# A change to a kernel

A Trainium2 kernel in raw Bass. Each change is traced through the code before it is run; then its result is given, and at the end why.

## The inputs

From the reference program:

~~~python
kernel_name = 'mk_gnn_resnorm_d2_gnn_r32_2c7373'
~~~

The reference program's inputs, by name, type and shape:

~~~text
x: float32 [3125, 256]
src: int32 [50000]
dst: int32 [50000]
edge_attr_3: float32 [50000, 3]
edge_weight: float32 [50000]
L0_gnn_Wn: float32 [3, 256, 256]
L0_gnn_bn: float32 [3, 256]
L0_gnn_Ws: float32 [3, 256, 256]
L0_gnn_bs: float32 [3, 256]
L1_gnn_W: float32 [256, 256]
L1_gnn_a_src: float32 [8, 32]
L1_gnn_a_dst: float32 [8, 32]
L1_gnn_edge_W: float32 [256, 3]
L1_gnn_edge_b: float32 [256]
L1_gnn_bias: float32 [256]
~~~

## The kernel

This version passes the check below. Parts that the changes do not touch are left out, as marked.

~~~python
from contextlib import ExitStack
import numpy as np
import concourse.bass as bass
from concourse import mybir
F32 = mybir.dt.float32
BF16 = mybir.dt.bfloat16
I32 = mybir.dt.int32
ALU = mybir.AluOpType
ACT = mybir.ActivationFunctionType
X = mybir.AxisListType.X
P = 128
SHIFT = 7
N = 3125
D = 256
E = 50000
HOPS = 3
HEADS = 8
HD = D // HEADS
EF = 3
NW = 26
HI = 32
USED = (N + P - 1) // P
EP = 125
EC = E // EP
U = 8
NC = 416
assert EP * EC == E and EC % U == 0 and NC % 16 == 0 and NC % U == 0 and NW % 2 == 0
assert NC >= (E + USED * (P - 1)) // P and NW * P >= N
# ... lines 29 to 34 stand in the diff
          debug=()):
    dbg = dict(debug)
    with ExitStack() as ctx:
        def sb(name, shape, dt=F32, where=ctx):
            return where.enter_context(nc.sbuf_tensor(name, shape, dt))
        def sem(name):
            return ctx.enter_context(nc.semaphore(name))
        def dram(name, shape):
            return nc.dram_tensor(name, shape, F32, kind="Internal").ap()
        rows_dram = [dram("rows_by_src", [P * NC, REC]), dram("rows_by_dst", [P * NC, REC])]
        h_dram = [dram("h_even", [NW * P, D]), dram("h_odd", [NW * P, D])]
        hh_dram = dram("gat_h", [NW * P, D])
        ss_dram = dram("gat_s_src", [NW * P, HEADS])
        edge_dram = dram("chunk_ends", [P, NB * 4])
        carry_dram = dram("chunk_carries", [HEADS, 16 * NB * 2])
        identf = sb("identf", [P, P])
        identb = sb("identb", [P, P], BF16)
# ... lines 52 to 81 stand in the diff
        table0 = sb("table0", [HI, P], F32, sort)
        table = sb("table", [HI, 2, P], F32, sort)
# ... lines 84 to 99 stand in the diff
        x0 = sb("x0", [P, NW, HX])
        stg = sb("stg", [P, 2, 2 * D])
        stgT = sb("stgT", [P, 2, 2 * D])
        elu = sb("elu", [P, 2, 2 * D])
        gath = sb("gath", [P, U, D])
# ... lines 105 to 113 stand in the diff
        sde = sb("sde", [P, NC, HEADS])
        alT = recs[0][:, 0:NC, :].rearrange("p (b c) k -> p b (c k)", b=NB)
        ends = sb("ends", [P, NB, 4])
        brk = acc[:, :, :].rearrange("p w d -> p (w d)")[:, 0:NB * (P + 1)]
        x0f = x0[:, :, :].rearrange("p w d -> p (w d)")
# ... lines 119 to 123 left out
        bank = [ctx.enter_context(nc.psum_tensor(f"bank{i}", [P, 512], F32)) for i in range(8)]
        s_const = sem("consts_made")
# ... lines 126 to 130 left out
        s_small = sem("small_weights_loaded")
        s_rec = sem("records_built")
# ... lines 133 to 137 left out
        s_hd = sem("histogram_step")
        s_cum = sem("window_starts_summed")
        s_base = sem("base_table_made")
# ... lines 141 to 145 left out
        s_tab = sem("table_copied")
        s_look = sem("table_read")
        s_upd = sem("table_updated")
        s_rank = sem("ranks_taken")
        s_eq = sem("rank_terms_ready")
        s_pos = sem("positions_ready")
        s_scat = [sem("records_scattered_even"), sem("records_scattered_odd")]
        s_leave = sem("records_leaving")
        s_idx = sem("indices_staged")
        s_back = sem("records_read_back")
# ... lines 156 to 163 stand in the diff
        s_oneh = sem("onehot_made")
        s_mm = sem("chunk_summed")
        s_add = sem("chunk_added")
# ... lines 167 to 172 left out
        s_new = sem("window_done")
        s_hst = sem("h_stored")
        s_ln = sem("layer_norm_step")
# ... lines 176 to 178 left out
        s_eaTs = sem("features_stored")
        s_lrow = sem("lo_broadcast")
        s_enc = sem("edge_encoded")
        s_relu = sem("encoding_clipped")
        s_hd_ = sem("h_dst_looked_up")
# ... lines 184 to 193 left out
        s_val = sem("values_scaled")
        s_vx = sem("exp_column_copied")
        s_out = sem("out_stored")
# ... lines 197 to 203 stand in the diff
        zero_tile = ohlo[:, 0:NC * REC * 2 // P, :].bitcast(F32).rearrange("p a b -> p (a b)")
        LN_STEPS = 6
        AL_ENDS = 6
        AL_CARRY = 17
        dotT = dot[:, :, :].rearrange("p (b c) h -> p b (c h)", b=NB)
# ... lines 209 to 212 left out
        def _(sp):
            sp.dma_start(src_i[0:EP, :], src.rearrange("(p c) -> p c", c=EC)).then_inc(s_in, 16)
            sp.dma_start(dst_i[0:EP, :], dst.rearrange("(p c) -> p c", c=EC)).then_inc(s_in, 16)
            sp.dma_start(w_in[0:EP, :], edge_weight.rearrange("(p c) -> p c", c=EC)).then_inc(s_in, 16)
            sp.dma_start(ea_in[0:EP, :, :], edge_attr.rearrange("(p c) k -> p c k", c=EC)).then_inc(s_in, 16)
            for m in range(2 * HOPS + 1):
                if m >= 1:
                    sp.wait_ge(s_wT_pe, m)
                mat = W if m == 2 * HOPS else (Wn, Ws)[m % 2][m // 2]
                sp.dma_start(wraw[:, :, :], mat.rearrange("(a p) k -> p a k", p=P)).then_inc(s_w, 16)
            for k in range(HOPS):
                sp.dma_start(bias2[0:1, k, :], bn[k:k + 1, :]).then_inc(s_small, 16)
                sp.dma_start(bias2[1:2, k, :], bs[k:k + 1, :]).then_inc(s_small, 16)
            with nc.allow_non_contiguous_dma(reason="three short columns"):
                sp.dma_start(ew4[0:EF, :], edge_W.rearrange("o k -> k o")).then_inc(s_small, 16)
            sp.dma_start(ew4[EF:EF + 1, :], edge_b.rearrange("(a o) -> a o", a=1)).then_inc(s_small, 16)
            for t, v in ((asrc_b, a_src.rearrange("(a h) d -> a (h d)", a=1)),
# ... lines 230 to 241 stand in the diff
            for t in (x0, hcur):
                sp.dma_start(t[:, 0:FULLW, 0:D], x[0:FULLW * P, :].rearrange("(w p) d -> p w d", p=P)).then_inc(s_x, 16)
                sp.dma_start(t[0:N - FULLW * P, FULLW, 0:D], x[FULLW * P:N, :]).then_inc(s_x, 16)
            for k in range(HOPS - 1):
                sp.wait_ge(s_new, NW * (k + 1))
                sp.dma_start(nodes(h_dram[k]), hcur[:, :, :]).then_inc(s_hst, 16)
            sp.wait_ge(s_new, NW * (HOPS + 1))
            sp.dma_start(nodes(hh_dram), x0[:, :, 0:D]).then_inc(s_hst, 16)
            sp.wait_ge(s_ln, LN_STEPS + 2)
            sp.dma_start(nodes(ss_dram), s_src[:, :, :]).then_inc(s_hst, 16)
            sp.wait_ge(s_al, AL_ENDS)
            sp.dma_start(edge_dram, ends[:, :, :].rearrange("p b k -> p (b k)")).then_inc(s_end, 16)
            sp.wait_ge(s_end, 16)
            sp.dma_start(eh[:, :, :, :].rearrange("h c b k -> h c (b k)"),
                         edge_dram.rearrange("(c h) k -> h c k", h=HEADS)).then_inc(s_end, 16)
            sp.wait_ge(s_al, AL_CARRY)
            sp.dma_start(carry_dram, eo[:, :, :, :].rearrange("h c b k -> h (c b k)")).then_inc(s_end, 16)
            sp.wait_ge(s_end, 48)
# ... lines 260 to 320 left out
        def _(pe):
# ... lines 322 to 331 left out
            for k in range(2):
                def count(t, start, stop):
# ... lines 334 to 342 left out
                count(0, True, False)
                with pe.Fori(1, groups - 1) as t:
                    count(t, False, False)
                count(groups - 1, False, True).then_inc(s_hist, 1)
                pe.wait_ge(s_hd, 10 * k + 4)
                pe.matmul(bank[1][0:HI, 0:1], triu[0:HI, 0:HI], small[:, 2:3], start=True, stop=True).then_inc(s_cum, 1)
                pe.wait_ge(s_hd, 10 * k + 9)
# ... lines 350 to 356 stand in the diff
                    q0 = (2 * (groups * k + t))
                    for s in range(2):
                        h = bank[3 + s][0:HI, :]
                        r = bank[5 + s]
                        if not first:
                            pe.wait_ge(s_hiTs, q0 + s - 1)
                            pe.wait_ge(s_rank, q0 + s - 1)
# ... lines 364 to 369 left out
                        for j in range(4):
                            i = pe.transpose(r[0:EP, j * EP:(j + 1) * EP],
                                             kst[0:EP, 4 * s + j:4 * s + j + 1].broadcast_to([EP, EP]),
                                             identf[0:EP, 0:EP])
                        i.then_inc(s_row, 1)
                    for j in range(U):
                        c = t * U + j
# ... lines 377 to 390 stand in the diff
            pe.wait_ge(s_rank, 4 * groups)
            def sum_chunks(k, t, first):
                for j in range(U):
# ... lines 394 to 396 left out
                    if not (first and j < 4):
# ... lines 398 to 400 left out
            def dense(k, t, first):
                parts = 4 if k < HOPS else 2
# ... lines 403 to 410 left out
                for s in range(2):
                    n = k * NW + 2 * t + s
                    pe.wait_ge(s_stTs, n + 1)
                    if not first:
                        pe.wait_ge(s_new, n - 1)
                    for q in range(parts):
# ... lines 417 to 425 stand in the diff
                    sum_chunks(k, t, False)
                dense(k, 0, k == 0)
                with pe.Fori(1, NW // 2) as t:
                    dense(k, t, False)
            dense(HOPS, 0, False)
# ... lines 431 to 465 stand in the diff
            pe.wait_ge(s_al, 4)
            for i in range(2 * NB):
# ... lines 468 to 470 left out
                pe.transpose(bank[i % 2][:, 0:P], a, identf[:, :]).then_inc(s_alT, 1)
            pe.wait_ge(s_ex, NB)
            for i in range(NB):
                if i >= 2:
                    pe.wait_ge(s_exs, i - 1)
                pe.transpose(bank[2 + i % 2][:, 0:P], alT[:, i, :], identf[:, :]).then_inc(s_exT, 1)
# ... lines 477 to 488 left out
        def _(act):
            for m in range(2 * HOPS + 1):
                act.wait_ge(s_wT_pe, m + 1)
                nc.scalar.copy(wT[:, m, :, :].rearrange("p a o -> p (a o)"), bank[m % 2][:, :]).then_inc(s_wT, 1)
            for k in range(2):
                act.wait_ge(s_seed, k + 1)
                nc.scalar.copy(table[:, 0, :], bank[2][0:HI, 0:P]).then_inc(s_tab, 1)
                def stage(c, j):
                    nc.scalar.copy(kst[0:EP, j:j + 4], key_f[0:EP, bass.ds(c, 4)]).then_inc(s_kst, 1)
                stage(0, 0)
                stage(4, 4)
                def step(t):
                    for j in range(U):
                        n = EC * k + t * U + j
                        if j % 4 == 0:
                            g = 2 * (groups * k + t) + j // 4
                            act.wait_ge(s_row, g + 1)
                            if k > 0 or not isinstance(t, int):
                                act.wait_ge(s_look, n - 4)
                            nc.scalar.copy(ohhiT[:, j:j + 4, :],
                                           bank[3 + j // 4][0:HI, 0:4 * EP].rearrange("p (a e) -> p a e", a=4)).then_inc(s_hiTs, 1)
                        if j % 4 == 2:
# ... lines 511 to 518 stand in the diff
            def dense(k, t):
                parts = 4 if k < HOPS else 2
                for s in range(2):
                    n = k * NW + 2 * t + s
                    act.wait_ge(s_stT, n + 1)
                    nc.scalar.copy(stgT[:, s, 0:parts * P], bank[4 + s][:, 0:parts * P]).then_inc(s_stTs, 1)
# ... lines 525 to 530 left out
            def stage_idx(p, t, h, first=False):
# ... lines 532 to 539 left out
                nc.scalar.copy(idx[:, 4 * h:4 * h + 4],
                               r[:, bass.ds(t * U + 4 * h, 4), col].bitcast(I32)).then_inc(s_idx, 1)
            act.wait_ge(s_back, 32)
            act.wait_ge(s_lo7, 2)
            for k in range(HOPS + 1):
# ... lines 545 to 550 left out
                with act.Fori(0, NW // 2) as t:
                    dense(k, t)
                if k == HOPS - 1:
                    act.wait_ge(s_ln, 4)
# ... lines 555 to 561 stand in the diff
            stage_idx(HOPS, 0, 1, True)
            def score(t):
                for j in range(U):
# ... lines 565 to 571 stand in the diff
                        stage_recs((t + 1) * U + j - 3, j - 3)
                        stage_idx(HOPS, t + 1, j // 4)
                    act.wait_ge(s_enc, n + 1)
                    if not (isinstance(t, int) and j < 2):
                        act.wait_ge(s_dot, n - 1)
                    nc.scalar.activation(encr[:, j % 2, :], bank[4 + j % 2][:, 0:D], ACT.Relu).then_inc(s_relu, 1)
                    act.wait_ge(s_hd_, n + 1)
                    act.nop(nofuse=True)
                    nc.scalar.copy(sde[:, bass.ds(n, 1), :].rearrange("p c h -> p (c h)"),
                                   bank[6 + j % 2][:, D:HX]).then_inc(s_sde, 1)
# ... lines 582 to 584 left out
            for i in range(2 * NB):
                act.wait_ge(s_alT, i + 1)
                nc.scalar.copy((alT if i < NB else dotT)[:, i % NB, :], bank[i % 2][:, 0:P]).then_inc(s_alTs, 1)
# ... lines 588 to 609 left out
            act.wait_ge(s_ln, LN_STEPS + 4 + 2 + 4)
            nc.scalar.activation(stat[:, :, 2], stat[:, :, 1], ACT.Sqrt).then_inc(s_sq, 1)
        @block.vector
        def _(dve):
# ... lines 614 to 616 left out
            v.tensor_copy(iota_f[:, :], iota_i[:, :]).then_inc(s_const, 1)
            v.tensor_copy(iota_b[:, :], iota_i[:, 0:P]).then_inc(s_const, 1)
# ... lines 619 to 624 stand in the diff
            v.tensor_copy(rec_i[0:EP, :, 1], dst_i[0:EP, :]).then_inc(s_rec, 1)
            v.tensor_copy(rec[0:EP, :, 2], w_in[0:EP, :]).then_inc(s_rec, 1)
# ... lines 627 to 637 stand in the diff
                dve.wait_ge(s_keys, 5 * k + 2)
                v.tensor_copy(lo_f[0:EP, :], lo_i[0:EP, :]).then_inc(s_keys, 1)
                dve.wait_ge(s_keys, 5 * k + 3)
                v.tensor_scalar(lo_i[0:EP, :], key[0:EP, :], SHIFT, None, ALU.logical_shift_right).then_inc(s_keys, 1)
                dve.wait_ge(s_keys, 5 * k + 4)
                v.tensor_copy(hi_f[0:EP, :], lo_i[0:EP, :]).then_inc(s_keys, 1)
                dve.wait_ge(s_keys, 5 * k + 5)
# ... lines 645 to 650 stand in the diff
                        i = v.tensor_scalar(ohlo[0:EP, bass.ds(c, 1), :].rearrange("p c k -> p (c k)"),
                                            iota_b[0:EP, :], lo_f[0:EP, bass.ds(c, 1)], None, ALU.is_equal)
# ... lines 653 to 655 left out
                v.tensor_copy(hist[:, :], bank[0][0:HI, 0:P]).then_inc(s_hd, 1)
                dve.wait_ge(s_hd, q + 1)
                v.tensor_reduce(small[:, 0:1], hist[:, :], X, ALU.add).then_inc(s_hd, 1)
                dve.wait_ge(s_hd, q + 2)
                v.tensor_scalar(small_i[:, 0:1], small[:, 0:1], float(P - 1), None, ALU.add).then_inc(s_hd, 1)
# ... lines 661 to 667 stand in the diff
                dve.wait_ge(s_hd, q + 5)
                v.tensor_scalar(small[:, 4:5], small[:, 3:4], float(P), None, ALU.mult).then_inc(s_hd, 1)
                dve.wait_ge(s_hd, q + 6)
                v.tensor_tensor_scan(table0[:, :], ones[0:HI, :], hist[:, :], small[:, 4:5], ALU.mult,
                                     ALU.add).then_inc(s_hd, 1)
                dve.wait_ge(s_hd, q + 7)
# ... lines 674 to 698 stand in the diff
                    dve.wait_ge(s_d, 3 * g + 1)
                    v.tensor_scalar(pos_i[0:EP, 1, :], pos_i[0:EP, 0, :], P - 1, None,
# ... lines 701 to 704 left out
                    if not first:
                        dve.wait_ge(s_scat[h], 16 * U * (groups // 2 * k + pair))
                    v.tensor_copy(leaving[0:EP, h, :, :], rec[0:EP, bass.ds(t * U, U), :]).then_inc(s_leave, 1)
                    v.scalar_tensor_tensor(out=place[0:EP, h, :], in0=pos_i[0:EP, 1, :], scalar=float(NC),
                                           in1=pos_i[0:EP, 2, :], op0=ALU.mult, op1=ALU.add).then_inc(s_pos, 1)
# ... lines 710 to 714 left out
            def los(k):
                dve.wait_ge(s_back, 32)
                ri = recs[k][:, 0:NC, :].bitcast(I32)
# ... lines 718 to 739 stand in the diff
                    cold = isinstance(t, int) and k == 0
                    m = n if k < HOPS else n + NC
                    if not (cold and j < 4):
                        dve.wait_ge(s_mm, n - 3)
                    if k < HOPS:
                        v.tensor_scalar(onehot[:, j % 4, :], iota_f[:, 0:P], lo_s[:, bass.ds(c, 1)],
                                        recs[0][:, bass.ds(c, 1), 2], ALU.is_equal, ALU.mult).then_inc(s_oneh, 1)
                    else:
                        v.tensor_scalar(onehot[:, j % 4, :], iota_f[:, 0:P], lo_s[:, bass.ds(c, 1)], None,
                                        ALU.is_equal).then_inc(s_oneh, 1)
                        dve.wait_ge(s_g[j], 16 * (turn(k) * (NC // U) + t + 1))
                        v.tensor_tensor(val[:, j % 4, 0:D].rearrange("p (h d) -> p h d", h=HEADS),
# ... lines 752 to 765 stand in the diff
                parts = 2 if k < HOPS else 1
                for s in range(2):
                    w = 2 * t + s
                    n = k * NW + w
                    if not first:
# ... lines 771 to 802 left out
            def layer_norm(q, r):
# ... lines 804 to 812 left out
                v.tensor_tensor(sq, hcur[:, :, :], hcur[:, :, :], ALU.mult).then_inc(s_d, 1)
                dve.wait_ge(s_d, r + 2)
                v.tensor_reduce(var, sq, X, ALU.add).then_inc(s_ln, 1)
                dve.wait_ge(s_ln, q + 3)
                v.tensor_scalar(var, var, 1.0 / D, EPS, ALU.mult, ALU.add).then_inc(s_ln, 1)
                dve.wait_ge(s_sq, 1 if q == 0 else 2)
                v.reciprocal(inv, root).then_inc(s_ln, 1)
                dve.wait_ge(s_ln, q + 5)
                v.tensor_tensor(hcur[:, :, :], hcur[:, :, :], inv.unsqueeze(2).broadcast_to([P, NW, D]),
                                ALU.mult).then_inc(s_ln, 1)
                dve.wait_ge(s_ln, q + 6)
            dve.wait_ge(s_x, 64)
            for k in range(HOPS):
                if k:
                    dve.wait_ge(s_hst, 16 * k)
                v.memset(acc[:, :, :], 0.0).then_inc(s_clr, 1)
                dve.wait_ge(s_clr, k + 1)
# ... lines 830 to 837 stand in the diff
                    dense(k, t, False)
            dve.wait_ge(s_new, HOPS * NW)
            R = 3 * 2 * groups + HOPS * NW
# ... lines 841 to 843 left out
            with dve.Fori(1, NW // 2) as t:
                dense(HOPS, t, False)
            dve.wait_ge(s_new, (HOPS + 1) * NW)
            h4 = x0[:, :, 0:D]
            pr = acc[:, :, 0:D]
            for i, (a, o) in enumerate(((asrc_b, s_src[:, :, :]), (adst_b, x0[:, :, D:HX]))):
                for w in range(2):
                    half = slice(w * NW // 2, (w + 1) * NW // 2)
                    v.tensor_tensor(pr[:, half, :], h4[:, half, :],
                                    a[:, :].unsqueeze(1).broadcast_to([P, NW // 2, D]), ALU.mult).then_inc(s_d, 1)
                    R += 1
                    dve.wait_ge(s_d, R)
                    for ww in range(w * NW // 2, (w + 1) * NW // 2):
                        ins = v.tensor_reduce(o[:, ww, :], pr[:, ww, :].rearrange("p (h d) -> p h d", h=HEADS),
                                              X, ALU.add)
# ... lines 859 to 865 stand in the diff
                    dve.wait_ge(s_lrow, n + 1)
# ... lines 867 to 873 stand in the diff
            def take_dot(n, j):
                dve.wait_ge(s_relu, n + 1)
                dve.wait_ge(s_sde, n + 1)
                v.tensor_tensor(prod[:, j % 2, :], encr[:, j % 2, :], bank[6 + j % 2][:, 0:D],
                                ALU.mult).then_inc(s_em, 1)
                dve.wait_ge(s_em, (HOPS - 1) * NW + n + 1)
                v.tensor_reduce(dot[:, bass.ds(n, 1), :].rearrange("p c h -> p (c h)"),
                                prod[:, j % 2, :].rearrange("p (h d) -> p h d", h=HEADS), X, ALU.add).then_inc(s_dot, 1)
# ... lines 882 to 888 left out
            al, do, sd = (z[:, :, :].rearrange("p c h -> p (c h)") for z in (s_sb, dot, sde))
            v.tensor_tensor(al, al, sd, ALU.add).then_inc(s_al, 1)
            dve.wait_ge(s_al, 1)
# ... lines 892 to 900 stand in the diff
            dve.wait_ge(s_alTs, 2 * NB)
            K = dotT
            v.memset(brk, 0.0).then_inc(s_lo, 1)
            dve.wait_ge(s_lo, 11)
            v.tensor_tensor(brk3[:, :, 1:P], K[:, :, 1:P], K[:, :, 0:P - 1], ALU.not_equal).then_inc(s_lo, 1)
            dve.wait_ge(s_lo, 12)
            v.tensor_scalar(brk, brk, -BIG, None, ALU.mult).then_inc(s_lo, 1)
            dve.wait_ge(s_lo, 13)
            for b in range(NB):
                ins = v.tensor_tensor_scan(sdeT[:, b, :], brk3[:, b, 0:P], alT[:, b, :], -BIG, ALU.add, ALU.max)
            ins.then_inc(s_lo, 1)
            dve.wait_ge(s_lo, 14)
            v.tensor_copy(ends[:, :, 0], sdeT[:, :, P - 1]).then_inc(s_lo, 1)
            v.tensor_copy(ends[:, :, 2], K[:, :, 0]).then_inc(s_lo, 1)
            v.tensor_copy(ends[:, :, 3], K[:, :, P - 1]).then_inc(s_lo, 1)
            dve.wait_ge(s_lo, 17)
# ... lines 917 to 953 left out
            v.tensor_tensor(p_[:, 0:NC - 1], k0[:, 0:NC - 1], sing[:, 1:NC], ALU.add).then_inc(s_x0z, 1)
            v.tensor_scalar(p_[:, NC - 1:NC], k0[:, NC - 1:NC], 1.0, None, ALU.mult).then_inc(s_x0z, 1)
# ... lines 956 to 962 left out
            ins.then_inc(s_lo, 1)
            dve.wait_ge(s_lo, 18)
            for b in range(NB):
                ins = v.tensor_tensor_scan(dotT[:, b, ::-1], brk3[:, b, 1:P + 1][:, ::-1], sdeT[:, b, ::-1],
                                           cin[:, b, 1:2], ALU.add, ALU.max)
            ins.then_inc(s_lo, 1)
            dve.wait_ge(s_lo, 19)
            for b in range(NB):
                v.tensor_tensor(alT[:, b, :], alT[:, b, :], dotT[:, b, :], ALU.subtract).then_inc(s_mx, 1)
# ... lines 972 to 983 stand in the diff
            dve.wait_ge(s_exs, NB)
# ... lines 985 to 992 stand in the diff
            dve.wait_ge(s_ln, q + 1)
            v.reciprocal(s_src[:, :, :], x0[:, :, D:HX]).then_inc(s_ln, 1)
            dve.wait_ge(s_ln, q + 2)
            for w in range(NW):
                ins = v.tensor_tensor(acc[:, w, 0:D].rearrange("p (h d) -> p h d", h=HEADS),
                                      acc[:, w, 0:D].rearrange("p (h d) -> p h d", h=HEADS),
                                      s_src[:, w, :].unsqueeze(2).broadcast_to([P, HEADS, HD]), ALU.mult)
# ... lines 1000 to 1002 left out
            v.tensor_tensor(acc[:, :, 0:D], acc[:, :, 0:D], bias_b[:, :].unsqueeze(1).broadcast_to([P, NW, D]),
                            ALU.add).then_inc(s_d, 1)
            R += 1
            dve.wait_ge(s_d, R)
            v.tensor_tensor(hcur[:, :, :], hcur[:, :, :], acc[:, :, 0:D], ALU.add).then_inc(s_d, 1)
# ... lines 1008 to 1012 left out
def kernel(**inputs):
# ... lines 1014 to 1017 left out
    for name in _INS:
        a = np.ascontiguousarray(inputs[name])
        arrays[f"in_{name}"] = a
        args.append(nc.dram_tensor(f"in_{name}", a.shape, mybir.dt.from_np(a.dtype), kind="ExternalInput").ap())
# ... lines 1022 to 1025 left out
~~~

## The check

Each version is built for the chip and then run in the instruction-level simulator with its race detector on. The run must end, and the outputs must be finite and agree with the reference within bounds. A version can fail by a data race, a semaphore race, a deadlock, NaN or inf, wrong values, a read of memory that it has not written, or a refusal by the build. The simulator fills memory that was never written with NaN and refuses most reads of bytes that still belong to an earlier tile.

## Change 1, to the kernel above

~~~diff
--- before.py
+++ after.py
@@ -29,6 +29,7 @@
 REC = 8
 HX = D + HEADS
 NB = NC // 16
+LAG = 2
 BIG = 1.0e38
 EPS = 1e-5
 def build(nc, x, src, dst, edge_attr, edge_weight, Wn, bn, Ws, bs, W, a_src, a_dst, edge_W, edge_b, bias, out,
@@ -52,30 +53,43 @@
         tri = sb("tri", [P, P])
         triu = sb("triu", [P, P])
         ones = sb("ones", [P, P])
-        iota_i = sb("iota_i", [P, NC], I32)
         iota_f = sb("iota_f", [P, NC])
         iota_b = sb("iota_b", [P, P], BF16)
         lane_i = sb("lane_i", [P, 1], I32)
         lane_f = sb("lane_f", [P, 1])
-        win = [sb("win_src", [1, NC], I32), sb("win_dst", [1, NC], I32)]
+        win_late = [sb(f"win_{key}_late", [1, NC + U], I32) for key in ("src", "dst")]
+        win_now = sb("win_dst_now", [1, NC], I32)
         wT = sb("wT", [P, 2 * HOPS + 1, 2, D])
-        bias2 = sb("bias2", [2, HOPS, D])
-        ew4 = sb("ew4", [4, D])
+        bias6 = sb("bias6", [6, HOPS, D], BF16)
+        ew36 = sb("ew36", [36, D], BF16)
+        onesb = sb("onesb", [6, P], BF16)
         asrc_b = sb("asrc_b", [P, D])
         adst_b = sb("adst_b", [P, D])
         bias_b = sb("bias_b", [P, D])
         sort = ExitStack()
         src_i = sb("src_i", [P, EC], I32, sort)
         dst_i = sb("dst_i", [P, EC], I32, sort)
-        w_in = sb("w_in", [P, EC], F32, sort)
-        ea_in = sb("ea_in", [P, EC, EF], F32, sort)
+        loads = sb("loads", [P, EC * (1 + EF)], F32, sort)
+        w_in = loads[:, 0:EC]
+        ea_in = loads[:, EC:].rearrange("p (c k) -> p c k", k=EF)
+        TERMS = 2 * EP + P
+        assert 4 * TERMS <= EC * (1 + EF)
+        terms = loads[:, 0:4 * TERMS].rearrange("p (c n) -> p c n", c=4)
         rec = sb("rec", [P, EC, REC], F32, sort)
         key_f = sb("key_f", [P, EC + U], F32, sort)
+        earlier = sb("earlier", [P, 2 * EP], F32, sort)
         kst = sb("kst", [P, U], F32, sort)
         lo_i = sb("lo_i", [P, EC], I32, sort)
         lo_f = sb("lo_f", [P, EC], F32, sort)
         hi_f = sb("hi_f", [P, EC], F32, sort)
         ohlo = sb("ohlo", [P, EC, P], BF16, sort)
+        early = ohlo[:, EC // 2:, :].rearrange("p c n -> p (c n)")
+        BW = HOPS * D
+        bias2 = early[0:2, 0:2 * BW].bitcast(F32).rearrange("p (k o) -> p k o", k=HOPS)
+        b_parts = early[0:2, 2 * BW:5 * BW].rearrange("p (a k o) -> p a k o", a=3, k=HOPS)
+        ew4 = early[0:4, 5 * BW:5 * BW + 2 * D].bitcast(F32)
+        ew_parts = early[0:4, 5 * BW + 2 * D:5 * BW + 5 * D].rearrange("p (a o) -> p a o", a=3)
+        iota_i = early[:, 5 * BW + 5 * D:5 * BW + 5 * D + 2 * NC].bitcast(I32)
         ohhi = sb("ohhi", [P, EC, HI], BF16, sort)
         ohhiT = sb("ohhiT", [HI, U, EP], F32, sort)
         hist = sb("hist", [HI, P], F32, sort)
@@ -84,16 +98,15 @@
         small = sb("small", [HI, 8], F32, sort)
         small_i = sb("small_i", [HI, 2], I32, sort)
         started = sb("started", [HI, NC], F32, sort)
-        terms = sb("terms", [P, 2, 4, 2 * P], F32, sort)
         rank = sb("rank", [P, U], F32, sort)
         pos_i = sb("pos_i", [P, 3, U], I32, sort)
         leaving = sb("leaving", [P, 2, U, REC], F32, sort)
         place = sb("place", [P, 2, U], I32, sort)
         wraw = sb("wraw", [P, 2, D], F32, sort)
         sort.close()
-        recs = [sb("recs_src", [P, NC + U, REC]), sb("recs_dst", [P, NC + U, REC])]
-        fst = sb("fst", [P, U, REC])
-        lo_s = sb("lo_s", [P, NC])
+        recs = [sb("recs_src", [P, NC + 2 * U, REC]), sb("recs_dst", [P, NC + U, REC])]
+        fst = sb("fst", [P, U, 40], BF16)
+        lo_s = sb("lo_s", [P, NC + U])
         lo_si = sb("lo_si", [P, NC], I32)
         acc = sb("acc", [P, NW, HX])
         hcur = sb("hcur", [P, NW, D])
@@ -105,9 +118,14 @@
         idx = sb("idx", [P, U], I32)
         onehot = sb("onehot", [P, 4, P])
         val = sb("val", [P, 4, HX])
+        parts12 = acc[:, :, :].rearrange("p w d -> p (w d)").bitcast(BF16)
+        h_parts = [parts12[:, i * NW * HX:(i + 1) * NW * HX].rearrange("p (w d) -> p w d", w=NW) for i in range(2)]
+        h_parts.append(recs[0][:, :, :].rearrange("p c k -> p (c k)").bitcast(BF16)[:, 0:NW * HX]
+                       .rearrange("p (w d) -> p w d", w=NW))
         encr = stg[:, 0, :].rearrange("p (s d) -> p s d", s=2)
         prod = stg[:, 1, :].rearrange("p (s d) -> p s d", s=2)
-        eaT = stgT[0:4, :, :]
+        eaT = stgT[0:36, :, :].rearrange("p s d -> p (s d)").bitcast(BF16)[:, 0:8 * P].rearrange("p (s d) -> p s d", s=2)
+        onehotb = sb("onehotb", [P, 4, P], BF16)
         stat = sb("stat", [P, NW, 4])
         s_sb = sb("s_sb", [P, NC, HEADS])
         dot = sb("dot", [P, NC, HEADS])
@@ -156,8 +174,10 @@
         s_lo = sem("los_ready")
         s_x = sem("x_loaded")
         s_lo7 = sem("lo_in_records")
+        s_split = sem("parts_split")
         s_kst = sem("keys_staged")
         s_fst = sem("records_staged")
+        s_fsl = sem("lo_staged")
         s_x0z = sem("x_tail_cleared")
         s_clr = sem("acc_cleared")
         s_g = [sem(f"rows_gathered{i}") for i in range(U)]
@@ -197,7 +217,18 @@
         s_dbg = sem("dbg")
         def nodes(t, cols=None):
             return t.rearrange("(w p) d -> p w d", p=P)
+        def windows(engine, row, c, n):
+            return nc.values_load_multi_w_load_instructions(
+                row[0:1, bass.ds(c, n)], engines=(engine,), min_val=0, max_val=NW - 1,
+                skip_runtime_bounds_check_because="a count of the USED windows, less one")[1]
         groups = EC // U
+        def split(eng, parts, full, sem_, q):
+            for i in range(3):
+                nc.vector.tensor_copy(parts[i], full).then_inc(sem_, 1)
+                eng.wait_ge(sem_, q + 2 * i + 1)
+                if i < 2:
+                    nc.vector.tensor_tensor(full, full, parts[i], ALU.subtract).then_inc(sem_, 1)
+                    eng.wait_ge(sem_, q + 2 * i + 2)
         def turn(k):
             return k if k < HOPS else k + 1
         FULLW = N // P
@@ -230,12 +261,20 @@
                          (adst_b, a_dst.rearrange("(a h) d -> a (h d)", a=1)),
                          (bias_b, bias.rearrange("(a o) -> a o", a=1))):
                 sp.dma_start(t[:, :], v.broadcast_to([P, D])).then_inc(s_small, 16)
+            sp.wait_ge(s_split, 6)
+            for a in range(3):
+                sp.dma_start(bias6[2 * a:2 * a + 2, :, :], b_parts[:, a, :, :]).then_inc(s_small, 16)
+            sp.wait_ge(s_split, 11)
+            for a in range(3):
+                for b in range(3):
+                    r0 = 4 * (3 * a + b)
+                    sp.dma_start(ew36[r0:r0 + 4, :], ew_parts[:, b, :]).then_inc(s_small, 16)
             sp.wait_ge(s_fill, 1)
             for r in rows_dram:
                 sp.dma_start(r.rearrange("(p c) k -> p (c k)", p=P), zero_tile).then_inc(s_fill, 16)
             for q in s_scat:
                 sp.wait_ge(q, 16 * EC)
-            sp.wait_ge(s_tab, 2 * EC + 2)
+            sp.wait_ge(s_tab, EC + 2)
             for k in range(2):
                 sp.dma_start(recs[k][:, 0:NC, :], rows_dram[k].rearrange("(p c) k -> p c k", p=P)).then_inc(s_back, 16)
             sp.wait_ge(s_x0z, 2)
@@ -350,7 +389,7 @@
                 pe.matmul(bank[1][0:1, 0:NC], ones[0:USED, 0:1], started[0:USED, :], start=True,
                           stop=True).then_inc(s_win, 1)
                 if k:
-                    pe.wait_ge(s_tab, EC + 1)
+                    pe.wait_ge(s_tab, EC // 2 + 1)
                 pe.matmul(bank[2][0:HI, 0:P], identf[0:HI, 0:HI], table0[:, :], start=True, stop=False,
                           skip_group_check=True).then_inc(s_seed, 1)
                 def rank_step(t, first):
@@ -377,14 +416,20 @@
                         n = EC * k + c
                         if j % 4 == 0:
                             pe.wait_ge(s_hiTs, q0 + j // 4 + 1)
-                        pe.wait_ge(s_tab, n + k + 1)
                         if not first and j % 4 == 0:
                             pe.wait_ge(s_rank, q0 + j // 4 - 1)
+                        if j % 2 == 0:
+                            pe.wait_ge(s_tab, (EC // 2 + 1) * k + U // 2 * t + j // 2 + 1)
                         pe.matmul(bank[7 * (j // 4)][0:EP, (j % 4) * P:(j % 4 + 1) * P], ohhiT[:, j, :],
-                                  table[:, j % 2, :], start=True, stop=True, skip_group_check=True).then_inc(s_look, 1)
-                        pe.matmul(bank[2][0:HI, 0:P], ohhi[0:EP, bass.ds(c, 1), :].rearrange("p c k -> p (c k)"),
-                                  ohlo[0:EP, bass.ds(c, 1), :].rearrange("p c k -> p (c k)"),
-                                  start=False, stop=False, skip_group_check=True).then_inc(s_upd, 1)
+                                  table[:, j // 2 % 2, :], start=True, stop=True,
+                                  skip_group_check=True).then_inc(s_look, 1)
+                        if j % 2:
+                            for c in (t * U + j - 1, t * U + j):
+                                i = pe.matmul(bank[2][0:HI, 0:P],
+                                              ohhi[0:EP, bass.ds(c, 1), :].rearrange("p c k -> p (c k)"),
+                                              ohlo[0:EP, bass.ds(c, 1), :].rearrange("p c k -> p (c k)"),
+                                              start=False, stop=False, skip_group_check=True)
+                            i.then_inc(s_upd, 1)
                 rank_step(0, k == 0)
                 with pe.Fori(1, groups) as t:
                     rank_step(t, False)
@@ -417,9 +462,9 @@
                         i = pe.matmul(bank[6 + s][:, 0:D], stgT[:, s, q * P:(q + 1) * P],
                                       wT[:, 2 * k + q // 2, q % 2, :], start=q == 0, stop=k == HOPS and q == parts - 1)
                     if k < HOPS:
-                        i = pe.matmul(bank[6 + s][:, 0:D], ones[0:2, :], bias2[:, k, :], start=False, stop=True)
+                        i = pe.matmul(bank[6 + s][:, 0:D], onesb[:, :], bias6[:, k, :], start=False, stop=True)
                     i.then_inc(s_lin, 1)
-            pe.wait_ge(s_small, 16 * (2 * HOPS + 5))
+            pe.wait_ge(s_small, 16 * (2 * HOPS + 5 + 12))
             for k in range(HOPS):
                 sum_chunks(k, 0, k == 0)
                 with pe.Fori(1, NC // U) as t:
@@ -431,35 +476,40 @@
             with pe.Fori(1, NW // 2) as t:
                 dense(HOPS, t, False)
             def score(t, first):
+                ws = windows(mybir.EngineType.PE, win_now, t * U, U)
                 for s in range(2):
                     g = 2 * t + s
                     pe.wait_ge(s_fst, g + 1)
+                    pe.wait_ge(s_fsl, g + 1)
                     if not first:
                         pe.wait_ge(s_eaTs, g - 1)
+                    pe.nop(nofuse=True)
                     for j in range(4):
-                        i = pe.transpose(bank[s][0:4, j * P:(j + 1) * P], fst[:, 4 * s + j, 3:7], identf[:, :])
+                        i = pe.transpose(bank[s][0:36, 0:2 * P].bitcast(BF16)[:, j * P:(j + 1) * P], fst[:, 4 * s + j, 0:36],
+                                         identb[:, :])
                     i.then_inc(s_eaT, 1)
                 for j in range(U):
                     n = t * U + j
                     if not (first and j < 2):
                         pe.wait_ge(s_oneh, HOPS * NC + n - 1)
-                    pe.transpose(bank[2 + j % 2][:, 0:P], fst[:, j, 7:8].broadcast_to([P, P]),
-                                 identf[:, :]).then_inc(s_lrow, 1)
+                    pe.transpose(bank[2 + j % 2][:, 0:P // 2].bitcast(BF16), fst[:, j, 36:37].broadcast_to([P, P]),
+                                 identb[:, :]).then_inc(s_lrow, 1)
                     if j % 4 == 0:
                         pe.wait_ge(s_eaTs, 2 * t + j // 4 + 1)
                     if not (first and j < 2):
                         pe.wait_ge(s_relu, n - 1)
-                    pe.matmul(bank[4 + j % 2][:, 0:D], eaT[:, j // 4, (j % 4) * P:(j % 4 + 1) * P], ew4[:, :],
+                    pe.matmul(bank[4 + j % 2][:, 0:D], eaT[:, j // 4, (j % 4) * P:(j % 4 + 1) * P], ew36[:, :],
                               start=True, stop=True).then_inc(s_enc, 1)
                     pe.wait_ge(s_oneh, HOPS * NC + n + 1)
                     if not (first and j < 2):
                         pe.wait_ge(s_dot, n - 1)
                         pe.wait_ge(s_sde, n - 1)
-                    w = pe.value_load(win[1][0:1, bass.ds(n, 1)], min_val=0, max_val=NW - 1)
-                    pe.matmul(bank[6 + j % 2][:, 0:HX], onehot[:, j % 4, :],
-                              x0[:, bass.ds(w, 1), :].rearrange("p c k -> p (c k)"), start=True, stop=True
-                              ).then_inc(s_hd_, 1)
-            pe.wait_ge(s_ln, LN_STEPS + 4)
+                    for i in range(3):
+                        mm = pe.matmul(bank[6 + j % 2][:, 0:HX], onehotb[:, j % 4, :],
+                                       h_parts[i][:, bass.ds(ws[j], 1), :].rearrange("p c k -> p (c k)"),
+                                       start=i == 0, stop=i == 2)
+                    mm.then_inc(s_hd_, 1)
+            pe.wait_ge(s_split, 22)
             score(0, True)
             with pe.Fori(1, NC // U) as t:
                 score(t, False)
@@ -511,8 +561,9 @@
                             act.wait_ge(s_eq, 5 * (2 * (groups * k + t) + j // 4) + 4)
                             act.nop(nofuse=True)
                             stage((t + 1) * U + j - 2, j - 2)
-                        act.wait_ge(s_upd, n + 1)
-                        nc.scalar.copy(table[:, (j + 1) % 2, :], bank[2][0:HI, 0:P]).then_inc(s_tab, 1)
+                        if j % 2:
+                            act.wait_ge(s_upd, EC // 2 * k + U // 2 * t + j // 2 + 1)
+                            nc.scalar.copy(table[:, (j // 2 + 1) % 2, :], bank[2][0:HI, 0:P]).then_inc(s_tab, 1)
                 step(0)
                 with act.Fori(1, groups) as t:
                     step(t)
@@ -555,7 +606,12 @@
                     nc.scalar.activation(stat[:, :, 2], stat[:, :, 1], ACT.Sqrt).then_inc(s_sq, 1)
             act.wait_ge(s_lo7, 3)
             def stage_recs(c, j):
-                nc.scalar.copy(fst[:, j:j + 4, :], recs[1][:, bass.ds(c, 4), :]).then_inc(s_fst, 1)
+                e = recs[1][:, bass.ds(c, 4), 2:8].bitcast(BF16)
+                nc.scalar.copy(fst[:, j:j + 4, 36], lo_s[:, bass.ds(c, 4)]).then_inc(s_fsl, 1)
+                for a in range(3):
+                    i = nc.scalar.copy(fst[:, j:j + 4, 12 * a:12 * a + 12].rearrange("p c (b f) -> p c b f", b=3),
+                                       e[:, :, 4 * a:4 * a + 4].unsqueeze(2).broadcast_to([P, 4, 3, 4]))
+                i.then_inc(s_fst, 1)
             stage_recs(0, 0)
             stage_recs(4, 4)
             stage_idx(HOPS, 0, 0, True)
@@ -565,7 +621,7 @@
                     n = t * U + j
                     if j % 4 == 0:
                         act.wait_ge(s_eaT, 2 * t + j // 4 + 1)
-                        nc.scalar.copy(eaT[:, j // 4, :], bank[j // 4][0:4, :]).then_inc(s_eaTs, 1)
+                        nc.scalar.copy(eaT[:, j // 4, :], bank[j // 4][0:36, 0:2 * P].bitcast(BF16)).then_inc(s_eaTs, 1)
                     if j % 4 == 3:
                         act.wait_ge(s_lrow, n + 1)
                         act.nop(nofuse=True)
@@ -619,6 +675,12 @@
             v.tensor_copy(lane_f[:, :], lane_i[:, :]).then_inc(s_const, 1)
             v.tensor_copy(identb[:, :], identf[:, :]).then_inc(s_const, 1)
             v.memset(key_f[0:EP, EC:EC + U], 0.0).then_inc(s_const, 1)
+            v.memset(earlier[0:EP, 0:EP], 1.0).then_inc(s_const, 1)
+            v.tensor_copy(earlier[0:EP, EP:2 * EP], tri[0:EP, 0:EP]).then_inc(s_const, 1)
+            dve.wait_ge(s_small, 16 * (2 * HOPS + 5))
+            split(dve, [b_parts[:, i, :, :] for i in range(3)], bias2, s_split, 0)
+            v.memset(onesb[:, :], 1.0).then_inc(s_split, 1)
+            split(dve, [ew_parts[:, i, :] for i in range(3)], ew4, s_split, 6)
             dve.wait_ge(s_in, 64)
             rec_i = rec[:, :, :].bitcast(I32)
             v.tensor_copy(rec_i[0:EP, :, 0], src_i[0:EP, :]).then_inc(s_rec, 1)
@@ -627,11 +689,14 @@
             v.tensor_copy(rec[0:EP, :, 3:6], ea_in[0:EP, :, :]).then_inc(s_rec, 1)
             v.memset(rec[0:EP, :, 6], 1.0).then_inc(s_rec, 1)
             v.memset(rec[0:EP, :, 7], 0.0).then_inc(s_rec, 1)
+            dve.wait_ge(s_rec, 6)
+            v.memset(terms[0:EP, :, :], 0.0).then_inc(s_rec, 1)
+            dve.wait_ge(s_rec, 7)
             dve.wait_ge(s_fill, 33)
             for k in range(2):
                 key = (src_i, dst_i)[k]
                 if k:
-                    dve.wait_ge(s_upd, EC)
+                    dve.wait_ge(s_upd, EC // 2)
                     dve.wait_ge(s_row, 2 * groups)
                 v.tensor_copy(key_f[0:EP, 0:EC], key[0:EP, :]).then_inc(s_keys, 1)
                 v.tensor_scalar(lo_i[0:EP, :], key[0:EP, :], P - 1, None, ALU.bitwise_and).then_inc(s_keys, 1)
@@ -645,6 +710,8 @@
                 v.tensor_tensor(ohhi[0:EP, :, :], hi_f[0:EP, :].unsqueeze(2).broadcast_to([EP, EC, HI]),
                                 iota_f[0:EP, 0:HI].unsqueeze(1).broadcast_to([EP, EC, HI]),
                                 ALU.is_equal).then_inc(s_oh, 1)
+                if k == 0:
+                    dve.wait_ge(s_small, 16 * (2 * HOPS + 5 + 12))
                 with dve.Fori(0, groups) as t:
                     for j in range(U):
                         c = t * U + j
@@ -661,7 +728,7 @@
                 dve.wait_ge(s_hd, q + 3)
                 v.tensor_scalar(small_i[:, 1:2], small_i[:, 0:1], SHIFT, None,
                                 ALU.logical_shift_right).then_inc(s_base, 1)
-                dve.wait_ge(s_base, 2 * k + 1)
+                dve.wait_ge(s_base, k + 1)
                 v.tensor_copy(small[:, 2:3], small_i[:, 1:2]).then_inc(s_hd, 1)
                 dve.wait_ge(s_cum, k + 1)
                 v.tensor_copy(small[:, 3:4], bank[1][0:HI, 0:1]).then_inc(s_hd, 1)
@@ -674,25 +741,30 @@
                 v.tensor_tensor(table0[:, :], table0[:, :], hist[:, :], ALU.subtract).then_inc(s_hd, 1)
                 v.tensor_scalar(started[:, :], iota_f[0:HI, :], small[:, 3:4], None, ALU.is_ge).then_inc(s_hd, 1)
                 dve.wait_ge(s_win, k + 1)
-                v.tensor_scalar(win[k][:, :], bank[1][0:1, 0:NC], -1.0, None, ALU.add).then_inc(s_base, 1)
-                dve.wait_ge(s_base, 2 * k + 2)
-                v.tensor_copy(small[0:1, 5:6], small[0:1, 3:4]).then_inc(s_hd, 1)
+                if k:
+                    v.tensor_scalar(win_now[:, :], bank[1][0:1, 0:NC], -1.0, None, ALU.add).then_inc(s_base, 1)
+                v.tensor_scalar(win_late[k][:, LAG:NC + LAG], bank[1][0:1, 0:NC], -1.0, None,
+                                ALU.add).then_inc(s_hd, 1)
                 def ranks(pair, h, first):
                     t = 2 * pair + h
                     g = groups * k + t
                     for q in range(2):
-                        tm = terms[0:EP, q, :, :]
+                        tm = terms[0:EP, :, :]
+                        if not (first and h == 0 and q == 0):
+                            dve.wait_ge(s_rank, 2 * g + q)
                         dve.wait_ge(s_row, 2 * g + q + 1)
                         for j in range(4):
-                            v.scalar_tensor_tensor(out=tm[:, j, 0:EP], in0=bank[5 + q][0:EP, j * EP:(j + 1) * EP],
-                                                   scalar=kst[0:EP, 4 * q + j:4 * q + j + 1], in1=tri[0:EP, 0:EP],
-                                                   op0=ALU.is_equal, op1=ALU.mult).then_inc(s_eq, 1)
+                            wide = (j % 2 + 1) * EP
+                            v.scalar_tensor_tensor(out=tm[:, j, 0:wide],
+                                                   in0=bank[5 + q][0:EP, j // 2 * 2 * EP:j // 2 * 2 * EP + wide],
+                                                   scalar=kst[0:EP, 4 * q + j:4 * q + j + 1],
+                                                   in1=earlier[0:EP, 2 * EP - wide:2 * EP], op0=ALU.is_equal, op1=ALU.mult).then_inc(s_eq, 1)
                         dve.wait_ge(s_look, EC * k + t * U + 4 * q + 4)
-                        v.tensor_tensor(tm[:, :, EP:EP + P],
+                        v.tensor_tensor(tm[:, :, 2 * EP:2 * EP + P],
                                         bank[7 * q][0:EP, :].rearrange("p (c n) -> p c n", c=4),
                                         ohlo[0:EP, bass.ds(t * U + 4 * q, 4), :], ALU.mult).then_inc(s_eq, 1)
                         dve.wait_ge(s_eq, 5 * (2 * g + q + 1))
-                        v.tensor_reduce(rank[0:EP, 4 * q:4 * q + 4], tm[:, :, 0:EP + P], X,
+                        v.tensor_reduce(rank[0:EP, 4 * q:4 * q + 4], tm[:, :, 0:2 * EP + P], X,
                                         ALU.add).then_inc(s_rank, 1)
                     dve.wait_ge(s_rank, 2 * g + 2)
                     v.tensor_copy(pos_i[0:EP, 0, :], rank[0:EP, :]).then_inc(s_d, 1)
@@ -718,22 +790,27 @@
                 q = 4 * k
                 v.tensor_scalar(lo_si[:, :], ri[:, :, k], P - 1, None, ALU.bitwise_and).then_inc(s_lo, 1)
                 dve.wait_ge(s_lo, q + 1)
-                v.tensor_copy(lo_s[:, :], lo_si[:, :]).then_inc(s_lo, 1)
+                v.tensor_copy(lo_s[:, 0:NC], lo_si[:, :]).then_inc(s_lo, 1)
                 dve.wait_ge(s_lo, q + 2)
-                v.scalar_tensor_tensor(out=lo_s[:, :], in0=lo_s[:, :], scalar=1.0, in1=recs[k][:, 0:NC, 6],
+                v.scalar_tensor_tensor(out=lo_s[:, 0:NC], in0=lo_s[:, 0:NC], scalar=1.0, in1=recs[k][:, 0:NC, 6],
                                        op0=ALU.add, op1=ALU.mult).then_inc(s_lo, 1)
                 dve.wait_ge(s_lo, q + 3)
-                v.tensor_scalar(lo_s[:, :], lo_s[:, :], -1.0, None, ALU.add).then_inc(s_lo, 1)
+                v.tensor_scalar(lo_s[:, 0:NC], lo_s[:, 0:NC], -1.0, None, ALU.add).then_inc(s_lo, 1)
                 dve.wait_ge(s_lo, q + 4)
             for q in s_scat:
                 dve.wait_ge(q, 16 * EC)
-            dve.wait_ge(s_tab, 2 * EC + 2)
+            dve.wait_ge(s_tab, EC + 2)
             for k in range(2):
                 v.memset(recs[k][:, NC:NC + U, :], 0.0).then_inc(s_lo7, 1)
             v.memset(x0[:, FULLW:NW, :], 0.0).then_inc(s_x0z, 1)
             v.memset(hcur[:, FULLW:NW, :], 0.0).then_inc(s_x0z, 1)
             los(0)
             def sum_chunks(k, t):
+                row = win_late[0 if k < HOPS else 1]
+                if isinstance(t, int):
+                    ws = [None] * LAG + list(windows(mybir.EngineType.DVE, row, LAG, U - LAG))
+                else:
+                    ws = windows(mybir.EngineType.DVE, row, t * U, U)
                 for j in range(U):
                     n = k * NC + t * U + j
                     c = t * U + j
@@ -752,14 +829,13 @@
                                         gath[:, j, :].rearrange("p (h d) -> p h d", h=HEADS),
                                         s_sb[:, bass.ds(c, 1), :].rearrange("p c h -> p (c h)").unsqueeze(2)
                                         .broadcast_to([P, HEADS, HD]), ALU.mult).then_inc(s_val, 1)
-                    if not (isinstance(t, int) and j < 2):
-                        add(k, n - 2, (j - 2) % U)
-            def add(k, n, j):
+                    if not (isinstance(t, int) and j < LAG):
+                        add(k, n - LAG, (j - LAG) % U, ws[j])
+            def add(k, n, j, w):
                 wide = D if k < HOPS else HX
                 b = bank[j % 4] if k < HOPS else bank[4 + j % 4]
                 dve.wait_ge(s_mm, n + 1)
                 dve.wait_ge(s_add, n) if not (isinstance(n, int) and n == 0) else None
-                w = dve.value_load(win[0 if k < HOPS else 1][0:1, bass.ds(n - k * NC, 1)], min_val=0, max_val=NW - 1)
                 a = acc[:, bass.ds(w, 1), 0:wide].rearrange("p c d -> p (c d)")
                 v.tensor_tensor(a, a, b[:, 0:wide], ALU.add).then_inc(s_add, 1)
             def dense(k, t, first):
@@ -830,8 +906,9 @@
                 sum_chunks(k, 0)
                 with dve.Fori(1, NC // U) as t:
                     sum_chunks(k, t)
-                for n in range(2):
-                    add(k, k * NC + NC - 2 + n, U - 2 + n)
+                ws = windows(mybir.EngineType.DVE, win_late[0], NC, LAG)
+                for n in range(LAG):
+                    add(k, k * NC + NC - LAG + n, U - LAG + n, ws[n])
                 dve.wait_ge(s_add, NC * (k + 1))
                 dense(k, 0, k == 0)
                 with dve.Fori(1, NW // 2) as t:
@@ -859,7 +936,14 @@
                     ins.then_inc(s_ln, 1)
                     dve.wait_ge(s_ln, LN_STEPS + 2 * i + w + 1)
             los(1)
-            v.tensor_copy(recs[1][:, 0:NC, 7], lo_s[:, :]).then_inc(s_lo7, 1)
+            full = dot[:, 0:NC // 2, :].rearrange("p c (a f) -> p (c a) f", f=4)
+            v.tensor_copy(full, recs[1][:, 0:NC, 3:7]).then_inc(s_split, 1)
+            dve.wait_ge(s_split, 12)
+            rb = recs[1][:, 0:NC, 2:8].bitcast(BF16)
+            split(dve, [rb[:, :, 4 * i:4 * i + 4] for i in range(3)], full, s_split, 12)
+            v.tensor_copy(lo_s[:, NC:NC + U], lo_s[:, NC - U:NC]).then_inc(s_lo7, 1)
+            dve.wait_ge(s_lo7, 3)
+            split(dve, [h_parts[i][:, :, :] for i in range(3)], x0[:, :, :], s_split, 17)
             def score(t):
                 for j in range(U):
                     n = t * U + j
@@ -867,7 +951,7 @@
                     cold = isinstance(t, int)
                     if not (cold and j < 4):
                         dve.wait_ge(s_hd_, n - 3)
-                    v.tensor_scalar(onehot[:, j % 4, :], bank[2 + j % 2][:, 0:P], lane_f[:, 0:1], None,
+                    v.tensor_scalar(onehotb[:, j % 4, :], bank[2 + j % 2][:, 0:P // 2].bitcast(BF16), lane_f[:, 0:1], None,
                                     ALU.is_equal).then_inc(s_oneh, 1)
                     if not (cold and j < 1):
                         take_dot(n - 1, (j - 1) % U)
@@ -892,9 +976,9 @@
             v.tensor_tensor(al, al, do, ALU.add).then_inc(s_al, 1)
             dve.wait_ge(s_al, 2)
             v.scalar_tensor_tensor(out=al, in0=al, scalar=0.2, in1=al, op0=ALU.mult, op1=ALU.max).then_inc(s_al, 1)
-            v.tensor_copy(lo_s[:, :], recs[1][:, 0:NC, :].bitcast(I32)[:, :, 1]).then_inc(s_lo, 1)
+            v.tensor_copy(lo_s[:, 0:NC], recs[1][:, 0:NC, :].bitcast(I32)[:, :, 1]).then_inc(s_lo, 1)
             dve.wait_ge(s_lo, 9)
-            v.scalar_tensor_tensor(out=lo_si[:, :].bitcast(F32), in0=lo_s[:, :], scalar=1.0, in1=recs[1][:, 0:NC, 6],
+            v.scalar_tensor_tensor(out=lo_si[:, :].bitcast(F32), in0=lo_s[:, 0:NC], scalar=1.0, in1=recs[1][:, 0:NC, 3:4].bitcast(BF16)[:, :, 1],
                                    op0=ALU.add, op1=ALU.mult).then_inc(s_lo, 1)
             dve.wait_ge(s_lo, 10)
             v.tensor_copy(sde[:, :, :], lo_si[:, :].bitcast(F32).unsqueeze(2).broadcast_to([P, NC, HEADS])).then_inc(s_al, 1)
@@ -972,12 +1056,12 @@
             v.tensor_scalar(lo_si[:, :], recs[1][:, 0:NC, :].bitcast(I32)[:, :, 1], P - 1, None,
                             ALU.bitwise_and).then_inc(s_lo, 1)
             dve.wait_ge(s_lo, 20)
-            v.tensor_copy(lo_s[:, :], lo_si[:, :]).then_inc(s_lo, 1)
+            v.tensor_copy(lo_s[:, 0:NC], lo_si[:, :]).then_inc(s_lo, 1)
             dve.wait_ge(s_lo, 21)
-            v.scalar_tensor_tensor(out=lo_s[:, :], in0=lo_s[:, :], scalar=1.0, in1=recs[1][:, 0:NC, 6],
+            v.scalar_tensor_tensor(out=lo_s[:, 0:NC], in0=lo_s[:, 0:NC], scalar=1.0, in1=recs[1][:, 0:NC, 3:4].bitcast(BF16)[:, :, 1],
                                    op0=ALU.add, op1=ALU.mult).then_inc(s_lo, 1)
             dve.wait_ge(s_lo, 22)
-            v.tensor_scalar(lo_s[:, :], lo_s[:, :], -1.0, None, ALU.add).then_inc(s_lo, 1)
+            v.tensor_scalar(lo_s[:, 0:NC], lo_s[:, 0:NC], -1.0, None, ALU.add).then_inc(s_lo, 1)
             dve.wait_ge(s_lo, 23)
             v.memset(acc[:, :, :], 0.0).then_inc(s_clr, 1)
             dve.wait_ge(s_clr, HOPS + 1)
@@ -985,8 +1069,9 @@
             sum_chunks(HOPS, 0)
             with dve.Fori(1, NC // U) as t:
                 sum_chunks(HOPS, t)
-            for n in range(2):
-                add(HOPS, HOPS * NC + NC - 2 + n, U - 2 + n)
+            ws = windows(mybir.EngineType.DVE, win_late[1], NC, LAG)
+            for n in range(LAG):
+                add(HOPS, HOPS * NC + NC - LAG + n, U - LAG + n, ws[n])
             dve.wait_ge(s_add, NC * (HOPS + 1))
             q = LN_STEPS + 4
             v.tensor_scalar(x0[:, :, D:HX], acc[:, :, D:HX], 1e-10, None, ALU.max).then_inc(s_ln, 1)
~~~

### Trace

1. Hunks in order.
- Constants: `LAG = 2`.
- Buffers: `win` becomes `win_late` and `win_now`. `bias6`, `ew36`, `onesb` and `earlier` are new. `w_in`, `ea_in` and `terms` lie in `loads`; `bias2`, `ew4`, their parts and `iota_i` lie in `ohlo`.
- `recs[0]` gets 2U spare rows, `fst` becomes bf16, `lo_s` grows by U.
- `h_parts` lie over `acc` and `recs[0]`; `eaT` is bf16 with 36 rows; `onehotb` is new.
- Semaphores `s_split` and `s_fsl`; helpers `windows` and `split`.
- SP: 12 more DMAs on `s_small`; the `s_tab` count is halved.
- PE: rank table read once per two chunks, bf16 bias and edge matmuls, three-part lookup of h, start on `s_split` 22.
- ACT: `s_tab` per pair, `stage_recs` in bf16.
- DVE: splits, wide terms, `win_late` writes, batched register loads, in-place split of `x0`.

2. Are the `s_split` counts right? One `split` makes five increments: copy, subtract, copy, subtract, copy. Bias gives 1 to 5, `onesb` 6, `ew4` 7 to 11, the copy to `full` 12, records 13 to 17, h 18 to 22. SP waits for 6 and 11, PE for 22. Inside `split` the waits are q+1 to q+5, which match. Only DVE increments it.

3. Are the overlays in `ohlo` freed in time? `early` starts at row 200 and needs 5·768 + 5·256 + 832 = 5952 of 25600 elements. `zero_tile` uses 416·8·2/128 = 52 rows, so it is disjoint. The first one-hot loop follows `dve.wait_ge(s_small, 16 * (2 * HOPS + 5 + 12))` for k = 0, so the DMAs out of the parts have landed. The first eleven loads are 6 + 2 + 3, matching 2·3 + 5, and SP issues the other twelve only after the splits. No hazard there.

4. Is `terms` safe over the loads? Four rows of 378 floats are 1512, under 1600. `dve.wait_ge(s_rec, 6)` precedes the memset and 7 follows it, so the copies out of `w_in` and `ea_in` are done. Even j writes only columns 0:125, and columns 125:250 of even j keep the zeros.

5. Do the paired table counts agree? For k = 0, t = 0, chunks 0 and 1 wait for `s_tab` ≥ 1, chunk 2 for 2, chunk 6 for 4; t = 1 starts at 5; t = 49, j = 6 needs 200. ACT gives one seed copy plus 200 per key, so 201, and key 1 starts at 201 + 1. SP and DVE wait for EC + 2 = 402 = 2·201. `s_upd` is 200 per key, and ACT waits t·4 + j//2 + 1. The slots `j // 2 % 2` are read and `(j // 2 + 1) % 2` written, and four pairs per trip keep the parity. The odd chunk adds its even partner through `earlier`, ones for the earlier chunk and `tri` for its own. Counts close.

6. Do the window loads read only written entries? Entries 2 to 417 of `win_late` are written. Trip 0 loads 2 to 7, trip 1 loads 8 to 15, trip 51 loads 408 to 415, the tail 416 and 417. Chunk n − 2 uses entry n, which holds window n − 2. Entries 0 and 1 are never loaded. The later wait on a write of key 0 is `s_hd` q + 1 of key 1. For key 1 the printed lines show no wait on `s_hd` 20, only waits on later DVE increments. The Trainium skill calls the VectorE queue strict FIFO, but that alone does not settle a read by the sequencer; this stays a minor doubt.

7. Are the bf16 records right? `full` holds NC·4 floats, exactly half of `dot`. `rb` takes float columns 2 to 7, twelve bf16; the copy to `full` is waited for at 12 before the first overwrite. The flag, formerly column 6, becomes part 0's fourth element, bf16 index 3, and that is `3:4` bitcast, element 1. `los(1)` reads column 6 before this. `lo_s[:, NC:NC + U]` is filled before `s_lo7` reaches 3, which ACT awaits, so the last trip's prefetch of `lo_s` and `recs[1]` up to 424 is covered.

8. Do `h_parts` fit, and who else uses those bytes? Two parts take 2·26·264 = 13728 bf16, the size of `acc`. The third takes 6864 of 432·16 = 6912 in `recs[0]`. `acc` last served as `pr`, whose reduces are awaited through `s_ln`. `recs[0]` is finished after the hops, its one-hots having been consumed before `s_new`. The later `acc` memset follows the score stage.

9. What does the h split do to its source? `split(dve, [h_parts[i][:, :, :] for i in range(3)], x0[:, :, :], s_split, 17)` executes `nc.vector.tensor_tensor(full, full, parts[i], ALU.subtract)` with `full` = all of `x0`, columns 0:D included. So `x0` is overwritten by residuals, and every other reader of h in `x0` matters. SP has
`sp.wait_ge(s_new, NW * (HOPS + 1))`
`sp.dma_start(nodes(hh_dram), x0[:, :, 0:D]).then_inc(s_hst, 16)`.
That DMA reads the very columns. Its start is released by the same `s_new` value, 104, that DVE awaits before computing the scores.

10. Does DVE learn that this DMA has finished reading? It would raise `s_hst` from 32 to 48. DVE's printed waits from `dve.wait_ge(s_new, (HOPS + 1) * NW)` to the subtract are: `s_d` (R), `s_ln` up to LN_STEPS + 4, `s_back` 32 and `s_lo` in `los(1)`, `s_split` 12 to 18, `s_lo7` 3. All but `s_back` are raised by DVE itself in the printed code, and `s_back` was met long before. The `s_hst` waits of DVE stand in the hop loop, at most 32.

11. Could something indirect order it? `s_ln` goes from DVE to SP, releasing the later store of `s_src`, and returns nothing. The gathers that follow `hh_dram` come back to DVE only through later stages. The original lines 859 to 865 are all in the diff and the lines of `los` are printed too, so no hidden wait sits there. The Trainium skill says the ordering with a DMA is its completion semaphore, and SBUF has separate ports for engines and DMA. The roughly four products and the reduces take time, but time is no ordering.

12. In the base version was this access absent? There, between the store and the score stage, DVE wrote only `x0[:, :, D:HX]`, disjoint from 0:D, and `x0[:, :, 0:D]` was merely read. The unordered write is new.

13. Remaining places. PE's transposes write bf16 with bf16 input, and the strides are even and contiguous. `eaT` holds 36 rows of 512 bf16 per half, and `eaTs` guards it. The three-part `onehotb` matmul starts with i = 0 and stops with i = 2 in one bank. `s_fsl` and `s_fst` each gain one per half trip, matching g + 1. No other fault appears.

14. Weighing: the subtract into `x0` has no ordering with the DMA that stores h, on every schedule, and nothing earlier is certain to fail. The likely detection is a race between the SP DMA's read of `x0[:, :, 0:D]` and DVE's write. The register load of `win_late[1]` is a weaker candidate of the same kind. A deadlock or wrong values are not indicated. The forecast is a data race.

Verdict before the run: it fails with a data race (chance of passing: 17 in 100).

### Result

The version failed with a data race.

~~~text
RaceCondition: Single-core race (core 0)
WRITE(x0) without proper synchronization with prior op READ(x0) that updates h_stored to 48, but this WRITE only waited on h_stored >= 32. The prior op is SDMA packets on HWDGE queue of SP (qSPDynamicHW) engines 0,1,2,3,4,5,6,7,8,9,10,11,12,13,14,15 (#44 on engine 0).
Prior Instruction I-112 :  SP DMACopy wait:S[window_done]>=104 out=[dt.float32@gat_h_set:[[256, 128], [32768, 26], [1, 256]]] in=[dt.float32@x0_set:[[6864, 128], [264, 26], [1, 256]]] queue=qSPDynamicHW mode=Copy oob_is_err=True cce_op=AluOpType.bypass single_packet=False ant_dge_precooked=True  update:S[h_stored]+=16
Current Instruction I-6309 : DVE TensorTensor wait:S[parts_split]>=18 out=[dt.float32@x0_set:[[6864, 128], [1, 6864]]] in=[dt.float32@x0_set:[[6864, 128], [1, 6864]], dt.bfloat16@acc_set:[[13728, 128], [1, 6864]]] op=AluOpType.subtract  update:S[parts_split]++1
~~~

## Trying a fix

Steps 9 to 12 found it: `x0_set` is read by SP's I-112, released at `window_done` 104, and subtracted into by DVE's I-6309, whose thread had seen only `h_stored` 32. A repair by a wait must await the complete store; 64 also counts the next `s_hst` DMA, so mixed increments cannot suffice.

~~~diff
--- before.py
+++ after.py
@@ -944,4 +944,5 @@
             v.tensor_copy(lo_s[:, NC:NC + U], lo_s[:, NC - U:NC]).then_inc(s_lo7, 1)
             dve.wait_ge(s_lo7, 3)
+            dve.wait_ge(s_hst, 64)
             split(dve, [h_parts[i][:, :, :] for i in range(3)], x0[:, :, :], s_split, 17)
             def score(t):
~~~

The four printed stores on `s_hst` sum to 64, so the wait covers the whole read of `x0`. It cannot hang on the printed lines: the fourth store needs `s_ln` at LN_STEPS + 2, which DVE has already passed. A later fault may still show, such as the load of `win_late[1]` or the overlays on `acc` and `recs[0]`; an unprinted store on `s_hst` is unlikely. A pass is more likely than not. Chance of passing: 77 in 100.

The patched version passed the check.

The run confirms that awaiting `s_hst` 64 orders the store's read before the subtract and that no deadlock follows; the patched version was not run on a chip. It is a cure. The wait also covers the store of `s_src`, which shares the semaphore, and gives up the overlap of both stores with the split's first copy. That copy only reads `x0`, so the wait could stand just before the first subtract.

## Why change 1 failed

Rule, from the Trainium skill's page on DMA and the message: a DMA's full completion count shows that it is done, a partial count does not, and where two in flight share a semaphore, the count that includes both shows that both are.

Before the change DVE wrote only columns D:HX of `x0` there, disjoint from the store's 0:D. On a chip a late read would store residuals in `gat_h`; harm is possible, though timing-dependent (not run).

The trace in hindsight. The forecast was right, by the reported pair: steps 9 to 11 decided it. Step 1 is false in "rank table read once per two chunks": PE's matmul on `table[:, j // 2 % 2, :]`, which raises `s_look`, still runs for every chunk. What comes once per two chunks is ACT's copy into `table`, with PE's wait for it on `s_tab` and PE's increment of `s_upd`; the forecast does not rest on it. Step 10's list of waits and step 12 hold.

Step 6's doubt about the register load of `win_late[1]` is not named by the message, and the patched version keeps those lines and passes, so the simulator accepts them; that settles nothing about the chip.

To carry over. When a change turns a buffer that was only read into scratch updated in place, list every DMA that still reads it and check that the first in-place write is ordered after that DMA's full completion count, by the writing engine's own wait or through another engine that waited for it.
